# A change to a kernel

A Trainium2 kernel in raw Bass. Each change is traced through the code before it is run; then its result is given, and at the end why.

## The inputs

From the reference program:

~~~python
kernel_name = 'mk_gnn_ffn_d2_gnn_r8_33c9d3'
~~~

The reference program's inputs, by name, type and shape:

~~~text
x: float32 [6250, 256]
src: int32 [106250]
dst: int32 [106250]
L0_gnn_W1: float32 [256, 256]
L0_gnn_b1: float32 [256]
L0_gnn_W2: float32 [256, 256]
L0_gnn_b2: float32 [256]
L0_gnn_prelu_a: float32 []
L0_ffn_W_ih: float32 [1024, 256]
L0_ffn_W_hh: float32 [1024, 256]
L0_ffn_b_ih: float32 [1024]
L0_ffn_b_hh: float32 [1024]
L0_ffn_W_lin: float32 [2, 256]
L0_ffn_b_lin: float32 [2]
L0_ffn_fw_att: float32 [1, 256]
L0_ffn_bw_att: float32 [1, 256]
L1_gnn_W: float32 [8, 256, 32]
L1_gnn_a: float32 [8, 64]
L1_ffn_router_w1: float32 [256, 128]
L1_ffn_router_b1: float32 [128]
L1_ffn_router_w2: float32 [128, 6]
L1_ffn_router_b2: float32 [6]
L1_ffn_expert_w1: float32 [6, 256, 256]
L1_ffn_expert_b1: float32 [6, 256]
L1_ffn_expert_w2: float32 [6, 256, 256]
L1_ffn_expert_b2: float32 [6, 256]
L1_ffn_expert_w3: float32 [6, 256, 256]
L1_ffn_expert_b3: float32 [6, 256]
~~~

## The kernel

This version passes the check below. Parts that the changes do not touch are left out, as marked.

~~~python
from contextlib import ExitStack
import concourse.bass as bass
from concourse import mybir
F32 = mybir.dt.float32
I32 = mybir.dt.int32
ALU = mybir.AluOpType
ACT = mybir.ActivationFunctionType
AX = mybir.AxisListType
P = 128
N = 6250
D = 256
NB = 49
NP_ = NB * P
# ... lines 14 to 16 left out
E = 106250
TIT = 16
JT = 8
NIT = 52
NT = NIT * TIT
NJ = NT // JT
EP = NT * P
H8 = 8
C = 125
L = 50
BIG = 1.0e30
# ... lines 28 to 43 left out
    def sb(self, name, shape, dt=F32):
        return self.ctx.enter_context(self.nc.sbuf_tensor(name, shape, dt))
    def ps(self, name, shape, dt=F32):
        return self.ctx.enter_context(self.nc.psum_tensor(name, shape, dt))
    def sem(self, name):
        Mem.semaphores.append(self.nc.alloc_semaphore(name=name))
        return Mem.semaphores[-1]
# ... lines 51 to 56 left out
def stage_constants(nc, cst, io):
    with ExitStack() as ctx:
# ... lines 59 to 74 left out
        def _(sp):
            sp.dma_start(dst_i[:], io["dstT"]).then_inc(loaded, 16)
            for name, view in cst["loads"]:
                sp.dma_start(cst[name][:], view).then_inc(loaded, 16)
            sp.wait_ge(loaded, 16 * (1 + len(cst["loads"])))
        @block.gpsimd
        def _(pool):
            pool.iota(ii[:], [[1, P]], base=0, channel_multiplier=0).then_inc(iota_ok, 1)
            pool.iota(own_i[:], [[1, 1]], base=0, channel_multiplier=1).then_inc(iota_ok, 1)
            pool.memset(cst["ident"][:], 0.0).then_inc(zeroed, 1)
# ... lines 85 to 92 left out
        def _(dve):
            dve.memset(cst["ones"][:], 1.0).then_inc(v, 1)
            dve.memset(cst["rel"][:, :, NT:NT + 2], 0.0).then_inc(v, 1)
            dve.wait_ge(iota_ok, 2)
            dve.tensor_copy(cst["iota"][:], ii[:]).then_inc(v, 1)
            dve.wait_ge(loaded, 16 * (1 + len(cst["loads"])))
            dve.tensor_copy(cst["first"][:, 0, :], dst_i[0:1, :]).then_inc(v, 1)
            dve.tensor_copy(cst["first"][:, 1, 0:NJ], dst_i[0:1, :].rearrange("p (g k) -> p g k", k=JT)[:, :, 0:1]
                            .rearrange("p g k -> p (g k)")).then_inc(v, 1)
# ... lines 102 to 106 left out
            dve.tensor_tensor(cst["rel"][:, 1, 0:NT].rearrange("p (g k) -> p g k", k=JT),
                              dst_f[:].rearrange("p (g k) -> p g k", k=JT),
                              ps[:, 2, 0:NJ].unsqueeze(2).to_broadcast([P, NJ, JT]), ALU.subtract).then_inc(v, 1)
# ... lines 110 to 119 left out
            dve.tensor_scalar(many[:], many[:], float(NP_), None, ALU.mult).then_inc(run_v, 1)
# ... lines 121 to 145 left out
            dve.tensor_copy(cst["window"][:], fixed[:]).then_inc(v, 1)
        @block.tensor
        def _(pe):
# ... lines 149 to 152 left out
            pe.matmul(ps[:, 2, 0:NJ], cst["ones"][0:1, :], heads, start=True, stop=True).then_inc(bc, 1)
def narrow_or_wide(cst, eng, program):
    for flag, joint in ((0, JT), (1, 1)):
        other_case = eng.value_load(cst["wide"][0:1, flag:flag + 1], min_val=0, max_val=1)
        with eng.If(other_case < 1):
# ... lines 158 to 164 stand in the diff
    ROUNDS = NT // RT
    turns = kind != "edge"
    firsts_of = {"edge": 0, "mid": 2, "last": 2}[kind]
    with ExitStack() as ctx:
        m = Mem(nc, ctx)
        rows = m.sb(f"{name}_rows", [P, RT, W])
        onehot = m.sb(f"{name}_onehot", [P, OG, JT, P])
        sel = m.sb(f"{name}_sel", [P, OG, P])
        raw = [m.sb(f"{name}_raw{b}", [P, W]) for b in range(4)]
        x = [m.sb(f"{name}_x{b}", [P, D]) for b in range(2)]
        low, inv = m.sb(f"{name}_low", [P, D]), m.sb(f"{name}_inv", [P, 1])
        window = [m.sb(f"{name}_window{b}", [P, 3, P]) for b in range(2)]
        part = [m.ps(f"{name}_part{b}", [P, 512]) for b in range(4)]
        fixed = m.ps(f"{name}_fixed", [P, 512])
        iota = fixed[:, 0:P]
        if bias is not None:
            bias_row, bias = bias, fixed[:, P:P + D]
        if turns:
            psT = [m.ps(f"{name}_psT{b}", [P, 512]) for b in range(2)]
        if kind == "mid":
# ... lines 185 to 191 stand in the diff
            at_node = [m.sb(f"{name}_at_node{b}", [P, 2, D]) for b in range(2)]
            row = [m.sb(f"{name}_row{b}", [P, D]) for b in range(2)]
            st, mv = m.sb(f"{name}_st", [P, 6]), m.sb(f"{name}_mv", [P, 2])
            var, std, rstd = (m.sb(f"{name}_{n}", [P, 1]) for n in ("var", "std", "rstd"))
        rows_in = [m.sem(f"{name}_rows_in{i}") for i in range(RT // G4)]
        summed, group_done, raw_ready = m.sem(f"{name}_summed"), m.sem(f"{name}_group_done"), m.sem(f"{name}_raw_ready")
        held = m.sem(f"{name}_held")
        onehot_ready, cleared = m.sem(f"{name}_onehot_ready"), m.sem(f"{name}_cleared")
        v, inverting, scaled = m.sem(f"{name}_v"), m.sem(f"{name}_inverting"), m.sem(f"{name}_scaled")
        ready, stored = m.sem(f"{name}_ready"), m.sem(f"{name}_stored")
# ... lines 202 to 204 left out
        std_in, std_ready, x1_ready = m.sem(f"{name}_std_in"), m.sem(f"{name}_std_ready"), m.sem(f"{name}_x1_ready")
        issue = m.sem(f"{name}_issue")
        alone_ready, alone_added, copied = (m.sem(f"{name}_{n}") for n in ("alone_ready", "alone_added", "copied"))
        deg_in, deg_turned, deg_v = m.sem(f"{name}_deg_in"), m.sem(f"{name}_deg_turned"), m.sem(f"{name}_deg_v")
        filled, fill_stored = m.sem(f"{name}_filled"), m.sem(f"{name}_fill_stored")
# ... lines 210 to 215 stand in the diff
        @block.sync
        def _(sp):
            sp.sem_inc(stored, 2 * per_store)
            if kind == "last":
                first = windows(mybir.EngineType.SP, 0, 2)
# ... lines 221 to 230 stand in the diff
                        sp.wait_ge(made_out, g + 3)
                    if kind == "last":
                        sp.wait_ge(x1_ready, g + 1)
                    sp.wait_ge(stored, per_store * g + 2 * per_store)
# ... lines 235 to 255 stand in the diff
        @block.scalar
        def _(act):
            act.sem_inc(raw_ready, 4)
            act.sem_inc(turned_out, 2)
# ... lines 260 to 269 stand in the diff
                    act.wait_ge(made, k + 1)
                if kind == "last":
                    act.wait_ge(turned_out, k + 2)
                act.sem_inc(issue, 1)
                put = turned_x[b][:] if kind == "mid" else acc[:, 0:2, bass.ds(at, P)]
                act.activation(put, psT[b][:, 0:D].rearrange("p (k n) -> p k n", k=2), ACT.Copy).then_inc(turned_out, 1)
            def copy_made(k, b):
                act.wait_ge(made, k + 3)
# ... lines 278 to 287 stand in the diff
                    if turns and not (opening and u < 2):
                        copy_turned(g - 2, u % 2, first and first[u - 2 if opening else u])
                    if kind == "mid" and not (opening and u < 3):
                        copy_made(g - 3, (u + 1) % 2)
                    act.wait_ge(group_done, g + 1)
                    act.wait_ge(scaled, g + 1)
# ... lines 294 to 314 stand in the diff
            dve.tensor_copy(iota, cst["iota"][:]).then_inc(held, 1)
            if bias is not None:
                dve.tensor_copy(bias, bias_row[:]).then_inc(held, 1)
            dve.wait_ge(held, 1 if bias is None else 2)
# ... lines 319 to 326 left out
                dve.tensor_tensor_scan(upto[:], cst["ones"][:, 0:NB], total[:], 0.0, ALU.mult, ALU.add
                                       ).then_inc(deg_v, 1)
# ... lines 329 to 334 left out
            def finish(g, u):
                b = u % 2
                at = [0]
                def link(ins):
                    at[0] += 1
                    ins.then_inc(v, 1)
                    dve.wait_ge(v, NV * g + at[0])
# ... lines 342 to 359 stand in the diff
                    dve.wait_ge(node_in[b], 16 * g + 32 - 16 * b)
                    link(dve.tensor_tensor(x[b][:], x[b][:], at_node[b][:, 1, :], ALU.add))
                link(dve.tensor_scalar(low[:], x[b][:], 0.0, cst["slope"][:, 0:1], ALU.min, ALU.mult))
                bent = dve.scalar_tensor_tensor(out=x[b][:], in0=x[b][:], scalar=0.0, in1=low[:], op0=ALU.max,
                                                op1=ALU.add)
                if kind == "mid":
# ... lines 366 to 385 left out
            def one_group(g, u):
# ... lines 387 to 389 left out
                dve.tensor_copy(sel[:, u % OG, 0:1], cst["shared"][:, bass.ds(g, 1)]).then_inc(onehot_ready, 1)
            def groups_of_tiles():
                dve.memset(rows[:, :, D:D + 1], 1.0).then_inc(cleared, 1)
# ... lines 393 to 398 left out
                def round_of(i, last):
                    for u in range(RG):
                        g = RG * i + u
                        if not last or u + LA < RG:
                            dve.wait_ge(raw_ready, g + LA + 1)
                            one_group(g + LA, u + LA)
                        finish(g, u)
# ... lines 406 to 408 left out
            def tiles_alone():
# ... lines 410 to 412 left out
                with dve.Fori(0, NT // 4) as i:
                    first = nc.values_load_multi_w_load_instructions(
                        cst["first"][0:1, 0, bass.ds(4 * i, 4)], engines=[mybir.EngineType.DVE], min_val=0,
                        max_val=NP_ - 1)[1]
                    for u in range(4):
# ... lines 418 to 421 left out
                        dve.wait_ge(summed, RT + 1 + t)
# ... lines 423 to 425 left out
                dve.wait_ge(alone_added, NT + 4)
                with dve.Fori(0, NJ // 4) as i:
                    first = windows(mybir.EngineType.DVE, 4 * i, 4)
                    for u in range(4):
                        g = 4 * i + u
                        dve.wait_ge(raw_ready, g + 3)
                        if kind == "last":
                            dve.wait_ge(turned_out, g + 1)
                        dve.tensor_copy(window[u % 2][:], acc[:, :, bass.ds(first[u], P)]).then_inc(copied, 1)
# ... lines 435 to 440 left out
        def _(pe):
            pe.sem_inc(summed, RT)
            pe.sem_inc(turned, 2)
            pe.sem_inc(made, 2)
            def count_starts():
                pe.wait_ge(deg_in, 16)
                pe.transpose(psT[0][:, 0:NB], by_block[:], cst["ident"][0:NB, 0:NB]).then_inc(deg_turned, 1)
# ... lines 448 to 451 left out
            def turn(g, b):
# ... lines 453 to 455 left out
                for k in range(2):
                    ins = pe.transpose(psT[b][:, k * P:(k + 1) * P], frm[:, k * P:(k + 1) * P], cst["ident"][:])
                ins.then_inc(turned, 1)
            def make(g, b):
                pe.wait_ge(turned_out, g + 3)
                pe.wait_ge(made_out, g + 2)
# ... lines 462 to 467 stand in the diff
                if turns and not (opening and u < 2) and not (isinstance(g, int) and g == NJ + 2):
                    turn(g - 2, u % 2)
            def groups_of_tiles():
                pe.wait_ge(cleared, 2)
                if kind == "mid":
                    count_starts()
                pe.wait_ge(rows_in[0], 16 * G4)
                pe.wait_ge(onehot_ready, 2)
                pe.matmul(part[0][:, 0:D + 1], sel[:, 0, :], rows[:, 0, 0:D + 1], start=True, stop=False)
                def round_of(i, opening=False, ending=False):
                    for u in range(RG):
# ... lines 479 to 490 stand in the diff
                        ins.then_inc(group_done, 1)
                        if not (ending and u == RG - 1):
                            pe.wait_ge(onehot_ready, 2 * g + 4)
                            pe.wait_ge(raw_ready, g + 2)
                            pe.matmul(part[(u + 1) % 4][:, 0:D + 1], sel[:, (u + 1) % OG, :], rows[:, t, 0:D + 1],
                                      start=True, stop=False).then_inc(summed, 1)
# ... lines 497 to 499 left out
                round_of(ROUNDS - 1, ending=True)
                for g in range(NJ, NJ + 3):
                    make_and_turn(g, g % RG)
            def tiles_alone():
                if kind == "mid":
                    count_starts()
# ... lines 506 to 512 stand in the diff
                            lhs = rows[:, t, k * P:(k + 1) * P] if k < 2 else cst["ones"][:]
                            ins = pe.matmul(part[t % 4][:, k * P:(k + 1) * P], lhs, onehot[:, t % 4, 0, :], start=True,
                                            stop=True)
                        ins.then_inc(summed, 1)
                def round_of(i, opening):
                    for u in range(RG):
                        g = RG * i + u
                        make_and_turn(g, u, opening)
                        pe.wait_ge(copied, g + 1)
# ... lines 522 to 529 stand in the diff
                    round_of(i, False)
                for g in range(NJ, NJ + 3):
                    make_and_turn(g, g % RG)
            for flag, program in ((0, groups_of_tiles), (1, tiles_alone)):
                other_case = pe.value_load(cst["wide"][0:1, flag:flag + 1], min_val=0, max_val=1)
# ... lines 535 to 543 left out
def stage_nodes(nc, cst, name, make, steps, loads=(), norm=True, keep=None, keep_row=False, hT=None, hT_add=None, proj=None,
                outs=(), rows_too=None, starts=None):
    turns = proj is not None
    with ExitStack() as ctx:
# ... lines 548 to 575 left out
        stored = [m.sem(f"{name}_stored{u}") for u in range(2)]
# ... lines 577 to 582 left out
        def load(eng, g, u):
            for i, src in enumerate(loads):
                eng.dma_start(bufs[u][i][:], batch(src, g)).then_inc(loaded[u], 16)
        @block.sync
        def _(sp):
            for u in range(2):
                sp.sem_inc(kept[u], 16)
                sp.sem_inc(rows_kept[u], 16)
                sp.sem_inc(stored[u], 16)
            if starts is not None:
                load(sp, 0, 0)
            def body(g, u, n):
# ... lines 595 to 599 left out
                if proj is not None:
                    sp.wait_ge(prod_out, BG * g + BG + 1)
                    for dram, a, b in outs:
                        sp.dma_start(batch(dram, g), y[u][:, :, a:b]).then_inc(stored[u], 16)
# ... lines 604 to 612 left out
            for u, count in ((0, NG - NG // 2), (1, NG // 2)):
# ... lines 614 to 617 left out
                if proj is not None:
                    sp.wait_ge(stored[u], 16 * no * count + 16)
# ... lines 620 to 638 left out
        def _(dve):
            dve.sem_inc(v, V0)
            def body(g, u, n):
                at = [0]
                def link(ins):
                    at[0] += 1
                    ins.then_inc(v, 1)
                    dve.wait_ge(v, V0 + nv * g + at[0])
                if loads:
                    dve.wait_ge(loaded[u], 16 * len(loads) * n + 16 * len(loads))
# ... lines 649 to 674 left out
        def _(act):
            act.sem_inc(turn_out, 1)
            act.sem_inc(prod_out, 1)
            def fix(g, u):
                act.wait_ge(hturned, g + 1)
                for k in range(2):
                    ins = act.activation(hfix[u][:, k, :], hT[:, k, bass.ds(g * BC, BC)], ACT.Identity,
                                         bias=hT_add[:, k:k + 1])
# ... lines 683 to 685 left out
            def body(g, u, n):
# ... lines 687 to 691 left out
                for b in range(BG + 1 if turns else 0):
# ... lines 693 to 698 left out
                    if b > 0 and proj is not None:
                        act.wait_ge(prod, BG * g + b + 1)
                        if b == 1:
                            act.wait_ge(stored[u], 16 * no * n + 16)
# ... lines 703 to 746 left out
def stage_load(nc, name, pairs):
    with ExitStack() as ctx:
# ... lines 749 to 751 left out
        def _(sp):
            for to, view in pairs:
                sp.dma_start(to if isinstance(to, bass.AP) else to[:], view).then_inc(done, 16)
# ... lines 755 to 761 left out
def stage_lstm_inputs(nc, cst, io, xT, mem):
    with ExitStack() as ctx:
        m = Mem(nc, ctx)
        bih, bhh = m.sb("bih", [P, 8]), m.sb("bhh", [P, 8])
        w_in, placed, summed = m.sem("xp_w_in"), m.sem("xp_placed"), m.sem("xp_summed")
# ... lines 767 to 769 left out
        def _(sp):
            sp.dma_start(bih[:], io["b_ih"]).then_inc(w_in, 16)
            sp.dma_start(bhh[:], io["b_hh"]).then_inc(w_in, 16)
            sp.dma_start(mem["wih"][:], rows2(io["WihT"])).then_inc(w_in, 16)
            sp.dma_start(mem["whh"][:], rows2(io["WhhT"])).then_inc(w_in, 16)
            sp.wait_ge(w_in, 64)
        @block.vector
        def _(dve):
            dve.memset(mem["nxt"][:], 0.0).then_inc(summed, 1)
            dve.tensor_copy(mem["xs"][:, 0], by_chunk[:, 0]).then_inc(placed, 1)
            dve.wait_ge(w_in, 64)
            dve.tensor_tensor(mem["gate_bias"][:], bih[:], bhh[:], ALU.add).then_inc(summed, 1)
            dve.wait_ge(placed, 2)
            dve.wait_ge(summed, 2)
        @block.scalar
        def _(act):
            act.activation(mem["xs"][:, 1], by_chunk[:, 1], ACT.Copy).then_inc(placed, 1)
            act.wait_ge(placed, 2)
def stage_sweeps(nc, cst, mem, name, sweeps, skip=0, unless=None, blanks=None):
# ... lines 789 to 791 left out
    with ExitStack() as ctx:
# ... lines 793 to 825 left out
        def _(pe):
# ... lines 827 to 834 left out
            def program():
                with pe.Fori(0, sweeps) as w:
                    with pe.Fori(0, LS // 2) as r:
                        for u in range(2):
                            from_inputs(2 * (r + R0) + u, u)
                            pe.wait_ge(h_ready[0], w * (LS + 1) + 2 * r + u + 1)
                            for half in range(2):
                                for q, gate in enumerate(GATES):
                                    col = gate * D + half * P
                                    pe.matmul(ps[u][half][:, q * C:(q + 1) * C], whh[:, 0, col:col + P], h[:, 0, :],
                                              start=False, stop=False, skip_group_check=True)
                            pe.wait_ge(h_ready[1], w * (LS + 1) + 2 * r + u + 1)
                            for half in range(2):
                                for q, gate in enumerate(GATES):
                                    col = gate * D + half * P
                                    ins = pe.matmul(ps[u][half][:, q * C:(q + 1) * C], whh[:, 1, col:col + P],
                                                    h[:, 1, :], start=False, stop=(q == 3), skip_group_check=True)
                                ins.then_inc(gates[half], 1)
                pe.wait_ge(judged, 2)
                pe.transpose(ps_far[0:1, :], far[:, 0:1], cst["ident"][:]).then_inc(far_turned, 1)
            only_if_needed(pe, program)
        @block.scalar
        def _(act):
            def program():
                with act.Fori(0, sweeps) as w:
                    with act.Fori(0, LS // 2) as r:
                        for u in range(2):
                            s = w * LS + 2 * r + u
                            for k in range(2):
                                act.wait_ge(gates[k], s + 1)
                                for q in (0, 1, 3, 2):
                                    to = qc[:, k, 0:C] if q == 3 else gs[:, k, q * C:(q + 1) * C]
                                    act.activation(to, ps[u][k][:, q * C:(q + 1) * C],
                                                   ACT.Tanh if q == 3 else ACT.Sigmoid,
                                                   bias=gate_bias[:, 4 * k + q:4 * k + q + 1]).then_inc(acted[k], 1)
                            for k in range(2):
                                act.wait_ge(c_ready[k], s + 1)
                                act.activation(tc[k][:], qc[:, k, C:2 * C], ACT.Tanh).then_inc(tc_ready[k], 1)
            only_if_needed(act, program)
        @block.gpsimd
        def _(pool):
            def program():
                hs = hist[:, :, 0:N].rearrange("p k (c s) -> p k s c", s=L)
                for k in range(2):
                    pool.sem_inc(noted[k], 1)
                with pool.Fori(0, sweeps) as w:
                    with pool.Fori(0, LS) as s:
                        for k in range(2):
                            pool.wait_ge(h_ready[k], w * (LS + 1) + s + 2)
                            pool.tensor_copy(hs[:, k, bass.ds(s + skip, 1), :].rearrange("p a c -> p (a c)"), h[:, k, :]
                                             ).then_inc(noted[k], 1)
            only_if_needed(pool, program)
        @block.vector
        def _(dve):
            def program():
                with dve.Fori(0, sweeps) as w:
                    dve.tensor_copy(start[:], nxt[:]).then_inc(loaded, 1)
                    dve.tensor_copy(qc[:, :, C:2 * C], nxt[:, 2:4, :]).then_inc(loaded, 1)
                    for k in range(2):
                        dve.wait_ge(noted[k], w * LS + 1)
                        dve.tensor_copy(h[:, k, :], nxt[:, k, :]).then_inc(h_ready[k], 1)
                    with dve.Fori(0, LS // 2) as r:
                        for u in range(2):
                            s = w * LS + 2 * r + u
                            for k in range(2):
                                dve.wait_ge(acted[k], 4 * s + 3)
                                dve.tensor_tensor(pr[k][:], gs[:, k, 0:2 * C], qc[:, k, :], ALU.mult
                                                  ).then_inc(mixed[k], 1)
                                dve.wait_ge(mixed[k], s + 1)
                                dve.tensor_tensor(qc[:, k, C:2 * C], pr[k][:, 0:C], pr[k][:, C:2 * C], ALU.add
                                                  ).then_inc(c_ready[k], 1)
                            for k in range(2):
                                dve.wait_ge(acted[k], 4 * s + 4)
                                dve.wait_ge(tc_ready[k], s + 1)
                                dve.wait_ge(noted[k], s + 1)
                                dve.tensor_tensor(h[:, k, :], gs[:, k, 2 * C:3 * C], tc[k][:], ALU.mult
                                                  ).then_inc(h_ready[k], 1)
                    for k in range(2):
                        dve.wait_ge(h_ready[k], w * (LS + 1) + LS + 1)
                        dve.wait_ge(c_ready[k], w * LS + LS)
                    for k in range(2):
                        dve.tensor_copy(nxt[:, k, 1:C], h[:, k, 0:C - 1]).then_inc(shifted, 1)
                        dve.tensor_copy(nxt[:, 2 + k, 1:C], qc[:, k, C:2 * C - 1]).then_inc(shifted, 1)
                    dve.wait_ge(shifted, 4 * w + 4)
                dve.tensor_tensor(dif[:], nxt[:], start[:], ALU.subtract).then_inc(loaded, 1)
                dve.wait_ge(loaded, 2 * sweeps + 1)
                dve.tensor_tensor(dif[:], dif[:], dif[:], ALU.mult).then_inc(judged, 1)
                dve.wait_ge(judged, 1)
                dve.tensor_reduce(far[:, 0:1], dif[:].rearrange("p k c -> p (k c)"), AX.X, ALU.max).then_inc(judged, 1)
                dve.wait_ge(far_turned, 1)
                dve.tensor_reduce(far[0:1, 1:2], ps_far[0:1, :], AX.X, ALU.max).then_inc(judged, 1)
                dve.wait_ge(judged, 3)
                dve.tensor_scalar(mem["settled"][:], far[0:1, 1:2], SETTLED * SETTLED, None, ALU.is_le
                                  ).then_inc(judged, 1)
            only_if_needed(dve, program)
def stage_gated_sums(nc, cst, io, hist, tail, proj):
    TC = 500
    NC_ = 13
    with ExitStack() as ctx:
# ... lines 934 to 937 left out
        wt, at = m.sb("hs_wt", [D // H8, H8, D]), m.sb("hs_at", [D // H8, 2, H8])
# ... lines 939 to 946 left out
        summed, less_ready, h2_ready = m.sem("gs_summed"), m.sem("gs_less_ready"), m.sem("gs_h2_ready")
# ... lines 948 to 952 left out
        def _(sp):
            for to, frm in ((wl, io["W_lin"]), (bl, io["b_lin"].to_broadcast([P, 2])), (fw, io["fw"]), (bw, io["bw"])):
                sp.dma_start(to[:], frm).then_inc(w_in, 16)
            sp.dma_start(wt[:], io["headWT"]).then_inc(heads_in, 16)
            sp.dma_start(at[:], io["headA"]).then_inc(heads_in, 16)
            sp.dma_start(proj[:, :, 0:D], rows2(io["headW"])).then_inc(heads_in, 16)
# ... lines 959 to 980 left out
        def _(act):
# ... lines 982 to 990 left out
            for i in range(NC_):
# ... lines 992 to 997 left out
                for k in range(2):
                    ins = act.activation(less[i % 2][:, k, 0:n], gate[i % 2][:, 0:n], ACT.Identity,
                                         scale=nfw[:, k:k + 1], bias=two[:, 0:1])
                ins.then_inc(less_ready, 1)
            act.wait_ge(heads_made, 1)
            act.activation(proj[:, :, D:D + 2 * H8], ps_head[:], ACT.Copy).then_inc(ended, 1)
# ... lines 1004 to 1073 left out
def stage_attention(nc, cst, io, table, x2, to, acc):
    G4, RB, RO, GI = 4, 4, 16, TIT // JT
    AHEAD = RB * TIT
    W = D + H8
    GE = JT * P
    with ExitStack() as ctx:
        m = Mem(nc, ctx)
        rows = m.sb("at_rows", [P, RB * TIT, W])
# ... lines 1082 to 1096 left out
        last = m.sb("at_last", [1, H8, 1])
# ... lines 1098 to 1101 left out
        onehot = m.sb("at_onehot", [P, RO, P])
        cuts = onehot[0:NJ].rearrange("g (k c) e -> g k (c e)", c=2)
        sel = m.sb("at_sel", [P, 4, P])
        raw = [m.sb(f"at_raw{b}", [P, W]) for b in range(2)]
        faded_raw = m.sb("at_faded_raw", [P, W])
        inv = m.sb("at_inv", [P, H8])
        x = [m.sb(f"at_x{b}", [P, D]) for b in range(2)]
        x2_row = [m.sb(f"at_x2_row{b}", [P, D]) for b in range(2)]
        part = [m.ps(f"at_part{i}", [P, 512]) for i in range(4)]
# ... lines 1111 to 1120 left out
        rows_in = [m.sem(f"at_rows_in{i}") for i in range(RB)]
# ... lines 1122 to 1127 left out
        summed, group_done, copied = m.sem("at_summed"), m.sem("at_group_done"), m.sem("at_copied")
        cleared, finishing = m.sem("at_cleared"), m.sem("at_finishing")
        x2_in = [m.sem(f"at_x2_in{b}") for b in range(2)]
        x_ready, stored = m.sem("at_x_ready"), m.sem("at_stored")
        forth_done, faded, added = m.sem("at_forth_done"), m.sem("at_faded"), m.sem("at_added")
        spread_out, scaled = m.sem("at_spread_out"), m.sem("at_scaled")
        block_turned = m.sem("at_block_turned")
        issue = m.sem("at_issue")
        block = ctx.enter_context(nc.Block())
        NV, ENDS, CARRIES, TURNS = 21, (2, 12), (9, 16), 6
        NF, FILL_ENDS, FILL_CARRY = 3, 12, 15
        def tiles_in_groups(eng, program, alone_rounds=0):
# ... lines 1140 to 1146 left out
        def windows(at, n):
            return nc.values_load_multi_w_load_instructions(cst["window"][0:1, bass.ds(at, n)],
                                                            engines=[mybir.EngineType.SP], min_val=0, max_val=NP_)[1]
        @block.sync
        def _(sp):
# ... lines 1152 to 1179 left out
            def program(n, u, left):
                if left == 3:
                    load(n + 3, (u + 1) % 2)
                first = windows(GI * n, 2 * GI if left else GI)
                for k in range(GI):
                    g = GI * n + k
                    sp.wait_ge(x_ready, g + 1)
                    sp.wait_ge(stored, 16 * g + 32)
                    sp.dma_start(to[bass.ds(first[k], P), :], x[k][:]).then_inc(stored, 16)
                    if left:
                        sp.dma_start(x2_row[k][:], x2[bass.ds(first[GI + k], P), :]).then_inc(x2_in[k], 16)
            tiles_in_groups(sp, program)
            sp.wait_ge(stored, 16 * NJ + 32)
            def ending(joint):
# ... lines 1194 to 1218 left out
        def _(act):
# ... lines 1220 to 1246 left out
            def program(joint):
                def copy_out(n, u, k):
                    g = GI * n + k
                    act.wait_ge(group_done, g + 1)
                    act.wait_ge(scaled, 3 * g + 3)
                    act.sem_inc(issue, 1)
                    act.activation(raw[k][:], part[(GI * u + k) % 4][:, 0:W], ACT.Copy).then_inc(copied, 1)
                def group(n, u, left):
                    for t in range(TIT):
                        if left:
                            prepare(n + 1, (u + 1) % RB, TIT + t)
                        if left >= 2:
                            prepare(n + 2, (u + 2) % RB, t)
                        if joint > 1 and t % JT == JT - 1:
                            copy_out(n, u, t // JT)
                tiles_in_groups(act, group)
            narrow_or_wide(cst, act, program)
        @block.vector
        def _(dve):
# ... lines 1266 to 1270 left out
                def link(ins):
                    mark(ins)
                    dve.wait_ge(f, at[0])
# ... lines 1274 to 1327 left out
                def link(ins):
                    mark(ins)
                    dve.wait_ge(v, NV * n + at[0] + 2)
# ... lines 1331 to 1387 left out
            def program(joint):
                alone = joint == 1
# ... lines 1390 to 1456 left out
                def group(n, u, left):
                    for t in range(TIT):
# ... lines 1459 to 1465 left out
                        if alone:
                            if t % 4 == 0:
                                first = nc.values_load_multi_w_load_instructions(
                                    cst["first"][0:1, 0, bass.ds(TIT * n + t, 4)], engines=[mybir.EngineType.DVE],
                                    min_val=0, max_val=NP_ - 1)[1]
# ... lines 1471 to 1497 left out
        def _(pe):
# ... lines 1499 to 1548 left out
            def program(joint):
                alone = joint == 1
# ... lines 1551 to 1603 left out
def stage_route(nc, cst, io, x3, xs_d, plan, weights):
    NF = 4
    with ExitStack() as ctx:
# ... lines 1607 to 1639 left out
        def _(sp):
            for to, frm in ((rw1, rows2(io["rw1"])), (rb1, io["rb1"]), (rw2, io["rw2"]), (rb2, io["rb2"].to_broadcast([P, NEXP]))):
                sp.dma_start(to[:], frm).then_inc(w_in, 16)
            for g in range(NG):
# ... lines 1644 to 1648 left out
                sp.dma_start(f[g % NF][0][:, :, 0:D], blocks_of(x3[0:NP_, :])[g]).then_inc(f_in[g % NF], 16)
# ... lines 1650 to 1662 left out
        def _(act):
# ... lines 1664 to 1686 left out
            def double(g):
                act.wait_ge(f_ready, g + 1)
                act.activation(f[g % NF][1][:, :, 0:D], f[g % NF][0][:, :, 0:D], ACT.Copy).then_inc(doubled, 1)
# ... lines 1690 to 1705 left out
        def _(pe):
# ... lines 1707 to 1735 left out
            def rank(g):
# ... lines 1737 to 1741 left out
                pe.matmul(psc[:, 1, :], cst["ones"][:], flat, start=True, stop=True).then_inc(ranked, 1)
# ... lines 1743 to 1753 left out
        def _(dve):
# ... lines 1755 to 1758 left out
            def measure(g):
                rows = f[g % NF][0]
# ... lines 1761 to 1771 left out
            def scale(g):
                rows = f[g % NF][0]
# ... lines 1774 to 1791 left out
                def link(ins):
                    mark(ins)
                    dve.wait_ge(v, NV * g + at[0] + 1)
# ... lines 1795 to 1861 left out
            step(dve.tensor_tensor_scan(upto[:], cst["ones"][0:1, 0:NEXP], nt[:], 0.0, ALU.mult, ALU.add))
# ... lines 1863 to 1888 left out
def stage_experts(nc, cst, xs_d, plan, allw, out):
    with ExitStack() as ctx:
# ... lines 1891 to 1895 left out
        ids = [m.sb(f"ex_ids{u}", [P, 2], I32) for u in range(2)]
# ... lines 1897 to 1906 left out
        added, issue = [m.sem(f"ex_added{u}") for u in range(2)], m.sem("ex_issue")
        block = ctx.enter_context(nc.Block())
        def load_plan(name, eng_type, at, n, top):
            return nc.values_load_multi_w_load_instructions(plan[name][0:1, bass.ds(at, n)], engines=[eng_type],
                                                            min_val=0, max_val=top)[1]
        @block.sync
        def _(sp):
# ... lines 1914 to 1919 left out
            with sp.Fori(0, STEPS // NX) as i:
                first = load_plan("row", mybir.EngineType.SP, NX * i + NX, NX, NEXP * REG)
                for u in range(NX):
                    sp.wait_ge(gated, NX * i + u + 1)
                    sp.sem_inc(issue, 1)
                    sp.wait_ge(turned, NX * i + u + 1)
                    sp.sem_inc(issue, 1)
# ... lines 1927 to 1932 left out
        def _(pool):
            def add(s, u, even=None, odd=None):
                pool.wait_ge(y_ready, s + 3)
                pool.sem_inc(issue, 1)
                if even is not None:
                    pool.wait_ge(added[0], even)
                    pool.sem_inc(issue, 1)
                    pool.wait_ge(added[1], odd)
                    pool.sem_inc(issue, 1)
# ... lines 1942 to 1954 left out
        def _(act):
# ... lines 1956 to 1958 left out
            def take(s, u):
                act.wait_ge(turned, s + 1)
                act.wait_ge(l1, s + 1)
                act.sem_inc(issue, 1)
                act.activation(xT[u][:], psT[u][:], ACT.Copy).then_inc(xT_ready, 1)
            def bend(s, u, ps, to, made, ready, used, col):
                act.wait_ge(used, s + 1)
                act.wait_ge(made, s + 3)
                act.sem_inc(issue, 1)
                for half in range(2):
                    act.activation(to[u][:, half, :], ps[u][:, half, :], ACT.Relu,
                                   bias=cur[u][:, col + half:col + half + 1]).then_inc(ready, 1)
# ... lines 1971 to 1979 left out
        def _(dve):
# ... lines 1981 to 1996 left out
            def steps_of(i):
                e = load_plan("expert", mybir.EngineType.DVE, NX * i + 1, NX + 1, NEXP - 1)
                for q in range(NX):
# ... lines 2000 to 2003 left out
                    if not (isinstance(i, int) and i == 0 and q < 2):
                        dve.wait_ge(added[u], 32 * (NX // 2 * i + q // 2))
                        dve.sem_inc(issue, 1)
# ... lines 2007 to 2062 left out
def build(nc, io, out):
    def dram(name, shape, dt=F32):
        return nc.dram_tensor(name, shape, dt, kind="Internal").ap()
    Mem.semaphores = []
    with ExitStack() as ctx:
        m = Mem(nc, ctx)
        cst = {
            "ident": m.sb("ident", [P, P]), "before": m.sb("before", [P, P]), "iota": m.sb("iota", [P, P]), "ones": m.sb("ones", [P, P]),
            "rel": m.sb("rel", [P, 2, NT + 2]), "first": m.sb("first", [1, 2, NT], I32),
            "wide": m.sb("wide", [1, 2], I32),
            "sel": m.sb("sel", [P, NJ]), "shared": m.sb("shared", [P, NJ]), "window": m.sb("window", [1, NJ], I32), "ids": m.sb("ids", [P, NT], I32),
            "own_p": m.sb("own_p", [P, 1]), "by_tile": m.sb("by_tile", [1, REG // T2]),
# ... lines 2075 to 2081 stand in the diff
        x2_d, xs_d = dram("x2_d", (NP_ + P, D)), dram("xs_d", (XR, RW))
        deg_d = dram("deg_d", (NP_ + P, 1))
        with ExitStack() as lctx:
            acc = Mem(nc, lctx).sb("acc", [P, 3, NP_ + P])
            hist = acc[:, 0:2, 0:NP_]
# ... lines 2087 to 2140 left out
def layout(z):
    import numpy as np
    a = {k: np.asarray(v) for k, v in z.items()}
    src = np.concatenate([a["src"], np.zeros(EP - E, np.int32)]).reshape(NT, P)
# ... lines 2145 to 2148 left out
    half_cols = lambda v: np.ascontiguousarray(v.reshape(-1, P).T)
    flat = dst.reshape(-1)
    ringed = np.concatenate([[-1], flat, [-1]]).astype(np.int32)
    groups = np.stack([ringed[j * JT * P:(j + 1) * JT * P + 2] for j in range(NJ)])
    halves = lambda w: np.ascontiguousarray(w.reshape(NEXP, 2, P, D).transpose(2, 0, 1, 3))
    cols2 = lambda b: np.ascontiguousarray(b.reshape(NEXP, 2, P).transpose(2, 0, 1))
# ... lines 2155 to 2160 stand in the diff
        "WihT": np.ascontiguousarray(a["L0_ffn_W_ih"].T), "WhhT": np.ascontiguousarray(a["L0_ffn_W_hh"].T),
        "b_ih": gate_cols(a["L0_ffn_b_ih"]), "b_hh": gate_cols(a["L0_ffn_b_hh"]),
        "W_lin": np.ascontiguousarray(a["L0_ffn_W_lin"].reshape(2, 2, P).transpose(2, 1, 0)),
        "b_lin": row(a["L0_ffn_b_lin"]), "fw": half_cols(a["L0_ffn_fw_att"]), "bw": half_cols(a["L0_ffn_bw_att"]),
        "dst_groups": groups, "headW": np.ascontiguousarray(a["L1_gnn_W"].transpose(1, 0, 2).reshape(D, D)),
# ... lines 2166 to 2174 left out
def kernel(**inputs):
# ... lines 2176 to 2180 left out
    io = {k: nc.dram_tensor(f"in_{k}", a.shape, mybir.dt.from_np(a.dtype), kind="ExternalInput").ap()
# ... lines 2182 to 2186 left out
~~~

## The check

Each version is built for the chip and then run in the instruction-level simulator with its race detector on. The run must end, and the outputs must be finite and agree with the reference within bounds. A version can fail by a data race, a semaphore race, a deadlock, NaN or inf, wrong values, a read of memory that it has not written, or a refusal by the build. The simulator fills memory that was never written with NaN and refuses most reads of bytes that still belong to an earlier tile.

## Change 1, to the kernel above

~~~diff
--- before.py
+++ after.py
@@ -158,7 +158,7 @@
             program(joint)
 def stage_row_pass(nc, cst, name, kind, table, to, degrees=None, w=None, bias=None, own=None, acc=None):
     G4 = 8
-    RT = 2 * TIT
+    RT = 4 * TIT
     RG = RT // JT
     OG, LA = 4, 3
     W = D + 4
@@ -185,7 +185,7 @@
             turned_x = [m.sb(f"{name}_xT{b}", [P, 2, P]) for b in range(2)]
             psY = m.ps(f"{name}_psY", [P, 512])
             y = [m.sb(f"{name}_y{b}", [P, D]) for b in range(2)]
-            fill = m.sb(f"{name}_fill", [P, NT * H8])
+            fill = m.sb(f"{name}_fill", [P, NT // 2])
             by_block = m.sb(f"{name}_by_block", [NB, P])
             deg, total, upto, none = (m.sb(f"{name}_{n}", [P, NB]) for n in ("deg", "total", "upto", "none"))
         if kind == "last":
@@ -210,6 +210,28 @@
         block = ctx.enter_context(nc.Block())
         per_store = 32 if degrees is not None and kind == "edge" else 16
         NV = {"edge": 2, "mid": 4, "last": 10}[kind]
+        row_in = [m.sem(f"{name}_row_in{q}") for q in range(2)]
+        BY_SP, SP_ROWS, ACT_ROWS = 84, 12, 8
+        SP_LAG = 3 if kind == "mid" else 1
+        def load_rows(eng, eng_type, q, i, at, n):
+            src = nc.values_load_multi_w_load_instructions(cst["row_ids"][0:1, bass.ds(P * i + at, n)],
+                                                           engines=[eng_type], min_val=0, max_val=NP_ - 1)[1]
+            for k in range(n):
+                eng.dma_start(rows[at + k:at + k + 1, RT - 1, 0:D], table[bass.ds(src[k], 1), :]
+                              ).then_inc(row_in[q], 16)
+        def sp_rows(sp, i, c):
+            if SP_ROWS * c < BY_SP:
+                if c == 0 and not (isinstance(i, int) and i == 0):
+                    sp.wait_ge(summed, RT * i + RT)
+                    sp.sem_inc(issue, 1)
+                load_rows(sp, mybir.EngineType.SP, 0, i, SP_ROWS * c, SP_ROWS)
+        def act_rows(act, i, c):
+            at = BY_SP + ACT_ROWS * c
+            if at < P:
+                if c == 0 and not (isinstance(i, int) and i == 0):
+                    act.wait_ge(summed, RT * i + RT)
+                    act.sem_inc(issue, 1)
+                load_rows(act, mybir.EngineType.Activation, 1, i, at, min(ACT_ROWS, P - at))
         def windows(eng_type, at, n):
             return nc.values_load_multi_w_load_instructions(cst["window"][0:1, bass.ds(at, n)], engines=[eng_type],
                                                             min_val=0, max_val=NP_)[1]
@@ -221,10 +243,13 @@
                 for b in range(2):
                     for c in range(2):
                         sp.dma_start(at_node[b][:, c, :], own[c][bass.ds(first[b], P), :]).then_inc(node_in[b], 16)
-            def round_of(i, last):
+            def round_of(i, last, alone):
                 first = windows(mybir.EngineType.SP, RG * i, RG if last else RG + firsts_of)
                 for u in range(RG):
                     g, b = RG * i + u, u % 2
+                    ahead = (u + SP_LAG) // RG
+                    if not alone and not (last and ahead):
+                        sp_rows(sp, i + ahead, (u + SP_LAG) % RG)
                     if kind == "edge":
                         sp.wait_ge(scaled, g + 5)
                     if kind == "mid":
@@ -235,21 +260,37 @@
                     frm = y[b] if kind == "mid" else x[b]
                     sp.dma_start(to[bass.ds(first[u], P), :], frm[:]).then_inc(stored, 16)
                     if per_store == 32:
-                        sp.dma_start(degrees[bass.ds(first[u], P), :], raw[u][:, D:D + 1]).then_inc(stored, 16)
+                        sp.dma_start(degrees[bass.ds(first[u], P), :], raw[u % 4][:, D:D + 1]).then_inc(stored, 16)
                     if kind == "last" and not (last and u >= RG - 2):
                         for c in range(2):
                             sp.dma_start(at_node[b][:, c, :], own[c][bass.ds(first[u + 2], P), :]
                                          ).then_inc(node_in[b], 16)
-            with sp.Fori(0, ROUNDS - 1) as i:
-                round_of(i, False)
-            round_of(ROUNDS - 1, True)
-            sp.wait_ge(stored, per_store * (NJ + 2))
+            def program(joint):
+                alone = joint == 1
+                if alone:
+                    with sp.Fori(0, ROUNDS) as i:
+                        sp.wait_ge(summed, RT * i + RT)
+                        for c in range(RG):
+                            sp_rows_alone(i, c)
+                else:
+                    for c in range(SP_LAG):
+                        sp_rows(sp, 0, c)
+                with sp.Fori(0, ROUNDS - 1) as i:
+                    round_of(i, False, alone)
+                round_of(ROUNDS - 1, True, alone)
+                sp.wait_ge(stored, per_store * (NJ + 2))
+            def sp_rows_alone(i, c):
+                if SP_ROWS * c < BY_SP:
+                    load_rows(sp, mybir.EngineType.SP, 0, i, SP_ROWS * c, SP_ROWS)
+            narrow_or_wide(cst, sp, program)
         @block.gpsimd
         def _(pool):
             for t in range(NT):
                 if t % G4 == 0:
                     pool.wait_ge(summed, t + G4)
                     pool.sem_inc(issue, 1)
+                if t % RT == RT - 1:
+                    continue
                 pool.indirect_dma_start(rows[:, t % RT, 0:D], None, table[0:NP_, :],
                                         bass.IndirectOffsetOnAxis(cst["ids"][:, t:t + 1], 0)
                                         ).then_inc(rows_in[t % RT // G4], 16)
@@ -260,10 +301,12 @@
             act.sem_inc(made_out, 2)
             if kind == "mid":
                 act.dma_start(by_block[:], degrees[0:NP_, :].rearrange("(b p) o -> b (p o)", p=P)).then_inc(deg_in, 16)
-                act.activation(fill[:], cst["ones"][:, 0:1].to_broadcast([P, NT * H8]), ACT.Copy, scale=-BIG
+                act.activation(fill[:], cst["ones"][:, 0:1].to_broadcast([P, NT // 2]), ACT.Copy, scale=-BIG
                                ).then_inc(filled, 1)
                 act.wait_ge(filled, 1)
-                act.dma_start(cst["runs"].rearrange("(p t) h -> p (t h)", p=P), fill[:]).then_inc(fill_stored, 16)
+                for q in range(2 * H8):
+                    act.dma_start(cst["runs"].rearrange("(p t) h -> p (t h)", p=P)[:, q * NT // 2:(q + 1) * NT // 2], fill[:]
+                                  ).then_inc(fill_stored, 16)
             def copy_turned(k, b, at):
                 act.wait_ge(turned, k + 3)
                 if kind == "mid":
@@ -278,10 +321,10 @@
                 act.wait_ge(stored, 16 * k + 16)
                 act.sem_inc(issue, 1)
                 act.activation(y[b][:], psY[:, 0:D], ACT.Copy).then_inc(made_out, 1)
-            def round_of(i, opening):
+            def round_of(i, opening, alone, ending=False):
                 first = None
                 if kind == "last":
-                    first = windows(mybir.EngineType.Activation, 0, 2) if opening else \
+                    first = windows(mybir.EngineType.Activation, 0, RG - 2) if opening else \
                         windows(mybir.EngineType.Activation, RG * i - 2, RG)
                 for u in range(RG):
                     g = RG * i + u
@@ -294,21 +337,37 @@
                     if per_store == 32:
                         act.wait_ge(stored, per_store * g + per_store)
                     act.sem_inc(issue, 1)
-                    act.activation(raw[u][:, 0:D + 1], part[u][:, 0:D + 1], ACT.Copy).then_inc(raw_ready, 1)
+                    act.activation(raw[u % 4][:, 0:D + 1], part[u % 4][:, 0:D + 1], ACT.Copy).then_inc(raw_ready, 1)
                     if kind == "last":
                         act.wait_ge(std_in, g + 1)
                         act.activation(std[:], var[:], ACT.Sqrt).then_inc(std_ready, 1)
-            round_of(0, True)
-            with act.Fori(1, ROUNDS) as i:
-                round_of(i, False)
-            first = windows(mybir.EngineType.Activation, NJ - 2, 2) if kind == "last" else None
-            for g in range(NJ, NJ + 3):
-                if turns and g < NJ + 2:
-                    copy_turned(g - 2, g % 2, first and first[g - NJ])
-                if kind == "mid":
-                    copy_made(g - 3, (g + 1) % 2)
+                    ahead = (u + 1) // RG
+                    if not alone and not (ending and ahead):
+                        act_rows(act, i + ahead, (u + 1) % RG)
+            def program(joint):
+                alone = joint == 1
+                if alone:
+                    with act.Fori(0, ROUNDS) as i:
+                        act.wait_ge(summed, RT * i + RT)
+                        for c in range(RG):
+                            act_rows(act, i, c)
+                else:
+                    act_rows(act, 0, 0)
+                round_of(0, True, alone)
+                with act.Fori(1, ROUNDS - 1) as i:
+                    round_of(i, False, alone)
+                round_of(ROUNDS - 1, False, alone, True)
+                finish_rounds()
+            def finish_rounds():
+                first = windows(mybir.EngineType.Activation, NJ - 2, 2) if kind == "last" else None
+                for g in range(NJ, NJ + 3):
+                    if turns and g < NJ + 2:
+                        copy_turned(g - 2, g % 2, first and first[g - NJ])
+                    if kind == "mid":
+                        copy_made(g - 3, (g + 1) % 2)
+            narrow_or_wide(cst, act, program)
             if kind == "mid":
-                act.wait_ge(fill_stored, 16)
+                act.wait_ge(fill_stored, 32 * H8)
         @block.vector
         def _(dve):
             dve.sem_inc(scaled, 4)
@@ -342,18 +401,18 @@
                 dve.wait_ge(raw_ready, g + 5)
                 if kind == "edge":
                     dve.wait_ge(scaled, g + 4)
-                link(dve.tensor_scalar(inv[:], raw[u][:, D:D + 1], 1.0, None, ALU.max))
+                link(dve.tensor_scalar(inv[:], raw[u % 4][:, D:D + 1], 1.0, None, ALU.max))
                 dve.sem_inc(inverting, 1)
                 link(dve.reciprocal(inv[:], inv[:]))
                 if kind == "edge":
                     dve.wait_ge(stored, per_store * g + per_store)
-                    dve.tensor_scalar(x[b][:], raw[u][:, 0:D], inv[:, 0:1], None, ALU.mult).then_inc(scaled, 1)
+                    dve.tensor_scalar(x[b][:], raw[u % 4][:, 0:D], inv[:, 0:1], None, ALU.mult).then_inc(scaled, 1)
                     return
                 if kind == "mid":
                     dve.wait_ge(turned, g + 1)
                 if kind == "last":
                     dve.wait_ge(stored, 16 * g + 16)
-                link(dve.scalar_tensor_tensor(out=x[b][:], in0=raw[u][:, 0:D], scalar=inv[:, 0:1], in1=bias,
+                link(dve.scalar_tensor_tensor(out=x[b][:], in0=raw[u % 4][:, 0:D], scalar=inv[:, 0:1], in1=bias,
                                               op0=ALU.mult, op1=ALU.add))
                 dve.sem_inc(scaled, 1)
                 if kind == "last":
@@ -462,6 +521,9 @@
                 for k in range(2):
                     ins = pe.matmul(psY[:, 0:D], turned_x[b][:, k, :], w[:, k, :], start=(k == 0), stop=(k == 1))
                 ins.then_inc(made, 1)
+            def rows_loaded(i):
+                for q, n in enumerate((BY_SP, P - BY_SP)):
+                    pe.wait_ge(row_in[q], 16 * n * i + 16 * n)
             def make_and_turn(g, u, opening=False):
                 if kind == "mid" and not (opening and u < 3):
                     make(g - 3, (u + 1) % 2)
@@ -479,12 +541,15 @@
                         g = RG * i + u
                         for t in range(JT * u, JT * u + JT):
                             if t % G4 == 0:
-                                pe.wait_ge(rows_in[t // G4], 16 * G4 * i + 16 * G4)
+                                by_pool = G4 - 1 if t + G4 == RT else G4
+                                pe.wait_ge(rows_in[t // G4], 16 * by_pool * i + 16 * by_pool)
                             if t == JT * u:
                                 pe.wait_ge(onehot_ready, 2 * g + 2)
+                            if t == RT - 1:
+                                rows_loaded(i)
                             if t == JT * u + JT // 2:
                                 make_and_turn(g, u, opening)
-                            ins = pe.matmul(part[u][:, 0:D + 1], onehot[:, u, t % JT, :], rows[:, t, 0:D + 1],
+                            ins = pe.matmul(part[u % 4][:, 0:D + 1], onehot[:, u % OG, t % JT, :], rows[:, t, 0:D + 1],
                                             start=False, stop=(t == JT * u + JT - 1))
                             if t < JT * u + JT - 1:
                                 ins.then_inc(summed, 1)
@@ -506,7 +571,10 @@
                 with pe.Fori(0, ROUNDS) as i:
                     for t in range(RT):
                         if t % G4 == 0:
-                            pe.wait_ge(rows_in[t // G4], 16 * G4 * i + 16 * G4)
+                            by_pool = G4 - 1 if t + G4 == RT else G4
+                            pe.wait_ge(rows_in[t // G4], 16 * by_pool * i + 16 * by_pool)
+                        if t == RT - 1:
+                            rows_loaded(i)
                         pe.wait_ge(alone_ready, RT * i + t + 1)
                         pe.wait_ge(alone_added, RT * i + t + 1)
                         for k in range(3):
@@ -522,8 +590,8 @@
                         pe.wait_ge(raw_ready, g + 1)
                         pe.wait_ge(alone_added, NT + 4)
                         for k in range(2):
-                            pe.transpose(part[u][:, k * P:(k + 1) * P], window[u % 2][:, k, :], cst["ident"][:])
-                        pe.matmul(part[u][:, D:D + 1], window[u % 2][:, 2, :], cst["ident"][:, 0:1], start=True,
+                            pe.transpose(part[u % 4][:, k * P:(k + 1) * P], window[u % 2][:, k, :], cst["ident"][:])
+                        pe.matmul(part[u % 4][:, D:D + 1], window[u % 2][:, 2, :], cst["ident"][:, 0:1], start=True,
                                   stop=True).then_inc(group_done, 1)
                 round_of(0, True)
                 with pe.Fori(1, ROUNDS) as i:
@@ -2075,7 +2143,8 @@
             "slope": m.sb("slope", [P, 1]), "start": m.sb("run_start", [P, NB], I32), "runs": dram("runs", (EP, H8)),
             "own_edges": dram("own_edges", (NT, H8, P)), "cut_lines": dram("cut_lines", (NT, 2 * P + 2)),
         }
-        cst["loads"] = [("slope", io["prelu_a"].to_broadcast([P, 1])), ("ids", io["srcT"])]
+        cst["row_ids"] = m.sb("row_ids", [1, NT // (4 * TIT) * P], I32)
+        cst["loads"] = [("row_ids", io["src_rows"]), ("slope", io["prelu_a"].to_broadcast([P, 1])), ("ids", io["srcT"])]
         stage_constants(nc, cst, io)
         tables = [dram(f"table{i}", (NP_ + P, D)) for i in range(2)]
         xn_d, x1_d = (dram(n, (NP_ + P, D)) for n in ("xn_d", "x1_d"))
@@ -2155,6 +2224,7 @@
     return {
         "x": np.concatenate([a["x"], np.zeros((NP_ + P - N, D), np.float32)]),
         "idx": tiles(src), "srcT": np.ascontiguousarray(src.T),
+        "src_rows": np.ascontiguousarray(src[4 * TIT - 1::4 * TIT]).reshape(1, -1),
         "dstT": np.ascontiguousarray(dst.T),
         "prelu_a": a["L0_gnn_prelu_a"].reshape(1, 1),
         "W1T": np.ascontiguousarray(a["L0_gnn_W1"].T), "W2T": np.ascontiguousarray(a["L0_gnn_W2"].T),
~~~

### Trace

1. Hunks in order.
 - `RT` goes from 32 to 64, so `RG` is 8 and `ROUNDS` is 832/64 = 13. `rows` doubles and `rows_in` grows from 4 to 8 semaphores.
 - `fill` shrinks to [P, 416].
 - New `row_in[0..1]`, `load_rows`, `sp_rows` and `act_rows`: slot 63 is loaded by 84 SP DMAs and 44 ACT DMAs.
 - The SP program is split by `narrow_or_wide`. Degree stores use `raw[u % 4]`. Pool skips `t % RT == 63`.
 - The `runs` fill becomes 16 DMAs, with a wait of `32 * H8`.
 - The ACT program is split and its opening `windows` widened; `raw`, `part` and `onehot` are indexed modulo 4.
 - PE gains `rows_loaded` and `by_pool`.
 - New `cst["row_ids"]` and input `src_rows`.

2. Input. `src[63::64]` gives rows 63, 127, ..., 831, which is 13 rows of 128, or 1664 ids. `row_ids` is `NT // (4 * TIT) * P` = 13*128 = 1664. Round i, partition p reads id `P * i + p`, which is src[64i+63][p], the same id that column t = 64i+63 of `srcT` gave Pool. The load joins `cst["loads"]`, and SP waits `16 * (1 + len(cst["loads"]))`, so the ids are written before any later stage. The destination [1, 256] matches `table[bass.ds(src[k], 1), :]`.

3. Coverage of slot 63. SP chunks c = 0..6 take 12 rows each: 0..83. ACT chunks start at 84, 92, 100, 108, 116, 124, the last with min(8, 4) = 4 rows, ending at 127. Per round the counts are 84*16 and 44*16, exactly `16 * n * i + 16 * n`. Column D is still set by `dve.memset(rows[:, :, D:D + 1], 1.0)`, which covers all 64 slots and is disjoint from 0:D.

4. Pool counts. Tiles 56..62 give `rows_in[7]` seven increments of 16 per round; `by_pool = G4 - 1 if t + G4 == RT` is 7 only at t = 56. The other seven semaphores get 8 each. Pool waits `t + G4`: with `summed` starting at 64, t = 64 waits 72, meaning tiles 0..7 are done. That suits 64 slots.

5. Can slot 63 be overwritten while PE reads it? Chunk 0 of round 1 waits `summed` >= 64*1+64 = 128, which is the start value 64 plus all 64 tiles. The 64th increment hangs on the `sel` matmul of group 7, the last reader of `rows[:, 63]`. The Trainium skill's TensorE page says matmuls start and complete in program order, so the earlier onehot matmul is finished too. Later chunks sit behind that wait on the same engine. Each engine has its own wait. Closed.

6. Can round i's `row_in` wait be met by round i+1's DMAs? Those issue only after round i's tile 63 is summed, which comes after PE passed the wait. The full count is demanded. No ambiguity.

7. Chunk schedule. For mid, `SP_LAG` 3: before the loop chunks 0, 1, 2; u=0..3 chunks 3..6 (u=4 gives chunk 7, empty), u=5 chunk 0 of the next round, u=6 chunk 1, u=7 chunk 2. For lag 1: chunk 0 before, u=0..5 chunks 1..6, u=7 next chunk 0. ACT: chunk 0 before, then 1..5 after u=0..4, and next chunk 0 after u=7. Round 12 suppresses the ahead chunks. Every chunk is issued once.

8. Does SP blocking at mid u=5 deadlock? SP has stored up to group 8i+4 and waits for PE to end group 8i+7. PE there needs make(8i+4), with `made_out` 8i+6, so copies up to 8i+3. `copy_made(8i+3)` waits `stored` 16(8i+3)+16, initial 32, so stores up to 8i+1. ACT's loop at 8i+7 does `copy_made(8i+4)`, needing stores up to 8i+2. Both are already issued. The next `sel` matmul needs onehot 8i+8, made by DVE at iteration 8i+5 after finish(8i+4), whose mid path waits no store. No cycle.

9. The same for last and edge at u=7: stores up to 8i+6 are out. `finish` of last waits stores up to g-2. PE's turn(8i+5) needs finish(8i+5), hence stores up to 8i+3, and node loads issued with store 8i+3. Edge ACT copy 8i+7 needs stores up to 8i+5. ACT's own wait after copying 8i+7 needs `raw_ready` 8i+9, meaning group 8i+4 copied. All lie behind the wait.

10. Is slot 63 of the current round late? Lag 1 issues chunk 6 at u=5, after store 8i+4; that needs only group 8i+4 finished. Mid issues it at u=3 after store 8i+2, made at PE group 8i+5. PE asks for it at t = 63, in group 8i+7. It arrives.

11. Alone branch. SP and ACT loop over 13 rounds on `summed` 64i+64; i=0 is met by `pe.sem_inc(summed, RT)`. PE reaches 128 after round 0, with DVE adding alone, needing no ACT copy. Both engines then enter the group rounds. `sp_rows_alone` is defined before the call.

12. Modulo indices. `RG` = 8 is a multiple of 4, so `u % 4` equals g % 4 for `raw`, `part` and `onehot`; PE's `(u + 1) % 4` wraps at u=7 to 0. DVE's `sel[:, u % OG]` fits u+LA up to 10. The hidden onehot line in `one_group` cannot be seen. The tail `g % RG` for 104..106 gives 0..2, with the right parity.

13. Windows in last: opening loads 6, indices u-2 = 0..5. Later rounds load 8 from `RG * i - 2`, at index u, the window of g-2. Correct.

14. Fill. 16 slices of 416 cover 6656 = NT*H8. 16 DMAs give 256 = `32 * H8`. `filled` still precedes them.

15. Space, mid, per partition: rows 66560, onehot 16384, sel 2048, raw 4160, x 2048, low 1024, inv 4, window 3072, turned_x 2048, y 2048, fill 1664, by_block 512, four of 196 = 784: 102356. If acc (76800) is live, 179156. Visible constants with `row_ids` 6656 and `first` 6656 come to about 26820, giving about 205976 of about 208 KiB. Weights and biases in left-out lines are unknown, so the total cannot be closed; about 7 KB remains. The shrunken `fill` offsets most of the growth of `rows`.

16. Registers: SP holds up to 10 window values and 12 row ids; ACT 8 and 8. Row-pass semaphores grow by 6. The Trainium skill gives no register count, and the freeing of semaphores is in left-out lines.

17. Weighing. No race, cycle or miscount is found. The riskiest access is the SP/ACT write of slot 63, closed by `wait_ge(summed, RT * i + RT)` and `rows_loaded(i)`. What remains is a build refusal over space or registers. The forecast is a pass.

Verdict before the run: it passes the check (chance of passing: 73 in 100).

### Result

The version passed the check. It also gave the right result on a Trainium2 chip.

## Why change 1 passed

A near version failed with a data race:

~~~text
RaceCondition: Single-core race (core 0)
WRITE(s1_rows) without proper synchronization with prior op READ(s1_rows) which is PE instruction #272, but this WRITE is only synchronized with PE instructions through #271. The current op is SDMA packets on HWDGE queue of Activation (qActDynamicHW) engines 0 (#44 on engine 0).
Prior Instruction I-11754 :  PE Matmult wait:S[s1_raw_ready]>=9 out=[dt.float32@s1_part0_set:[[512, 128], [1, 257]]] in=[dt.float32@s1_rows_set+16380:[[16640, 128], [1, 257]], dt.float32@s1_sel_set:[[512, 128], [1, 128]]] start_tensor_calc=True stop_tensor_calc=False tile_size=(128, 128) tile_position=(0, 0)  update:S[s1_summed]++1
[cut]
~~~

From that version to this one:

~~~diff
--- before.py
+++ after.py
@@ -223,5 +223,5 @@
             if SP_ROWS * c < BY_SP:
                 if c == 0 and not (isinstance(i, int) and i == 0):
-                    sp.wait_ge(group_done, RG * i)
+                    sp.wait_ge(summed, RT * i + RT)
                     sp.sem_inc(issue, 1)
                 load_rows(sp, mybir.EngineType.SP, 0, i, SP_ROWS * c, SP_ROWS)
@@ -229,4 +229,7 @@
             at = BY_SP + ACT_ROWS * c
             if at < P:
+                if c == 0 and not (isinstance(i, int) and i == 0):
+                    act.wait_ge(summed, RT * i + RT)
+                    act.sem_inc(issue, 1)
                 load_rows(act, mybir.EngineType.Activation, 1, i, at, min(ACT_ROWS, P - at))
         def windows(eng_type, at, n):
~~~

The riskiest new access is the reload of `rows[:, 63]` by the SP and ACT queues. Group 7's last one-hot matmul raises `group_done`, but the `sel` matmul issued after it still reads that slot into `part[0]`. It raises `summed` when done.

In the near version `act_rows` had no wait of its own. ACT had only passed `act.wait_ge(group_done, g + 1)` for its copy of group 7, so the write was ordered after PE instruction #271 and not after #272.

The message matches. Instruction I-11754 waits `s1_raw_ready` >= 9, which is `g + 2` for g = 7. It reads at offset 16380 = 63 × 260 and updates `s1_summed`. The racing write is on `qActDynamicHW`.

This version adds `act.wait_ge(summed, RT * i + RT)`. For i = 1 that is 128: the initial 64 plus 64 increments, the last of them from that `sel` matmul. SP's old `sp.wait_ge(group_done, RG * i)` left the same gap and was replaced too. The message names only ACT, so an SP race in the near version is likely but not run.

The deciding rule comes from the code and the message: a wait must cover the slot's last reader. The Trainium skill's TensorE page adds that matmuls complete in program order, so the 128th count also covers the earlier readers.

The trace in hindsight. The forecast was right. Step 5 decided it: it named the `sel` matmul of group 7 as the last reader of slot 63 and tied the 64th increment to it, which is the pair in the near version's message. Step 7 placed ACT's next chunk 0 after u=7, where that race arose.



Recounted and holding: 84 + 44 = 128 rows, 7 Pool loads on `rows_in[7]`, 16 × 416 = 6656, 102356 and about 205976 bytes.

The result settles the doubts left open in steps 15 and 16 on space, registers and semaphores: the build accepted them. Steps 8 and 11 rested partly on left-out DVE lines, and step 12 on the hidden one-hot line. The pass contradicts none of them.

To carry over. When loads of a reused buffer slot move to another engine's queue, find the last instruction that reads the slot and check that the new wait can be met only once that instruction is complete, for instance because it counts that instruction's own increment or, where that reader is a matmul, the increment of a later matmul. A group-done signal raised one matmul earlier does not cover it.
